# A change to a kernel

A Trainium2 kernel in raw Bass. Each change is traced through the code before it is run; then its result is given, and at the end why.

## The inputs

From the reference program:

~~~python
kernel_name = 'mk_seq_postln_d2_jaxref_r8_f668f7'
~~~

The reference program's inputs, by name, type and shape:

~~~text
L0_attn_inp: float32 [16, 256, 128]
L0_attn_W_in: float32 [128, 512]
L0_attn_conv_w: float32 [4, 1, 256]
L0_attn_conv_b: float32 [256]
L0_attn_W_x: float32 [256, 32]
L0_attn_W_dt: float32 [256, 256]
L0_attn_b_dt: float32 [256]
L0_attn_W_out: float32 [256, 128]
L0_attn_A: float32 [256, 16]
L0_attn_D: float32 [256]
L0_ffn_w_gate: float32 [352, 128]
L0_ffn_w_up: float32 [352, 128]
L0_ffn_w_down: float32 [128, 352]
L1_attn_Wq: float32 [128, 128]
L1_attn_Wk: float32 [128, 128]
L1_attn_Wv: float32 [128, 128]
L1_attn_Wo: float32 [128, 128]
L1_attn_lambda_q1: float32 [8]
L1_attn_lambda_k1: float32 [8]
L1_attn_lambda_q2: float32 [8]
L1_attn_lambda_k2: float32 [8]
L1_attn_ln_w: float32 [16]
L1_attn_ln_b: float32 [16]
L1_ffn_k0: bool [256, 512]
L1_ffn_k1: bool [512, 512]
L1_ffn_k2: bool [512, 128]
L1_ffn_s0: float32 []
L1_ffn_s1: float32 []
L1_ffn_s2: float32 []
~~~

## The kernel

This version passes the check below. Parts that the changes do not touch are left out, as marked.

~~~python
import math
from contextlib import ExitStack
import concourse.bass as bass
from concourse import mybir
ALU = mybir.AluOpType
ACT = mybir.ActivationFunctionType
AX = mybir.AxisListType
F32 = mybir.dt.float32
BF16 = mybir.dt.bfloat16
I32 = mybir.dt.int32
U8 = mybir.dt.uint8
P = 128
BATCH, SEQ, DM = 16, 256, 128
TILES = BATCH * SEQ // P
# ... lines 15 to 33 left out
ATT_COLS, ATT_N = layout([
    ("wqkv", 3 * DM), ("wo", DM), ("cos", 2 * DM), ("sin", 2 * DM), ("lam", 32), ("lnwc", 1), ("lnbc", 1),
# ... lines 36 to 41 left out
def wait(eng, sem, value):
    if not (isinstance(value, int) and value <= 0):
        eng.wait_ge(sem, value)
def min_group(a, b):
    return min(a, b) if isinstance(a, int) else a
# ... lines 47 to 109 left out
def mamba_phase(nc, k):
# ... lines 111 to 117 left out
    with ctx:
# ... lines 119 to 134 left out
        xT = sb("xT", [P, 2, SEQ + 3])
# ... lines 136 to 167 left out
        xT_ready = sem("xT_ready")
# ... lines 169 to 217 left out
        def _(dve):
# ... lines 219 to 264 left out
            nc.vector.memset(xT[:], 0.0).then_inc(zeros_ready, 1)
# ... lines 266 to 309 left out
        def _(act):
            def took_xT(m):
                act.wait_ge(x_turned, m + 1)
                nc.scalar.activation(xT[:, :, 1:SEQ + 1], pp[0][:].rearrange("p (a b) -> p a b", a=2),
                                     ACT.Copy).then_inc(xT_ready, 1)
            def took_z(m, c):
                act.wait_ge(z_done, CH * m + c + 1)
                nc.scalar.activation(zraw[:, c], pp[c][:], ACT.Copy).then_inc(z_took, 1)
# ... lines 318 to 328 left out
            def took_bc(m):
                act.wait_ge(bc_done, m + 1)
                wait(act, bc_out, 16 * m)
                nc.scalar.activation(bcs[:], pp[0][0:2 * NS, :], ACT.Copy).then_inc(bc_took, 1)
# ... lines 333 to 347 left out
            def decays(n, i):
# ... lines 349 to 353 left out
                if before[0] >= 0 and not POOL_C[before[1]]:
                    act.wait_ge(hcd_ready, on_dve(before[0], before[1] + 1))
                    nc.scalar.activation(dA[g % RA][:, :, 0:1], zero[:], ACT.Copy)
# ... lines 357 to 386 left out
            nc.scalar.activation(wz[:], pp[1][:, DI:2 * DI], ACT.Copy).then_inc(wz_ready, 1)
# ... lines 388 to 444 left out
        def _(pe):
            def mm(out, lhsT, rhs, start=True, stop=True):
                return nc.tensor.matmul(out, lhsT, rhs, start=start, stop=stop)
# ... lines 448 to 452 left out
            def conv(m, c):
                pe.wait_ge(xT_ready, m + 1)
                wait(pe, z_took, CH * m)
                for t in range(TAPS):
                    last = mm(pp[c][:], wk[:, t, P * c:P * c + P], xT[:, :, t:t + SEQ], t == 0, t == TAPS - 1)
                last.then_inc(conv_done, 1)
            def z_proj(m, c):
# ... lines 460 to 464 left out
                mm(pp[c][:], wz[:, P * c:P * c + P], xT[:, :, 1:SEQ + 1]).then_inc(z_done, 1)
            def bc_proj(m):
                pe.wait_ge(u_ready, CH * m + CH)
                for c in range(CH):
                    last = mm(pp[0][0:2 * NS, :], w_x[:, 2 * NS * c:2 * NS * c + 2 * NS], u[:, m % 2, c],
                              c == 0, c == CH - 1)
                last.then_inc(bc_done, 1)
            def dt_proj(m, mc):
                if mc:
                    pe.wait_ge(bc_took, m + 1)
                for c in range(CH):
                    last = mm(pp[1 - mc][:], w_dt[:, DI * c + P * mc:DI * c + P * mc + P], u[:, m % 2, c],
                              c == 0, c == CH - 1)
                last.then_inc(dt_done, 1)
            def accumulate(n, i):
# ... lines 480 to 487 left out
                if i in (SKIP_AT, SKIP_AT + 1):
                    mm(yac[c][:], diag[:, c], u[:, n % 2, c], False, False)
                mm(yac[c][:], ident, hC[:, g % RH], s == 0, s == NS - 1).then_inc(acc_done, 1)
            def project_out(m):
                pe.wait_ge(y_step, CH * m + CH)
                pe.wait_ge(sp_step, 7 * min(m + 2, GROUPS - 1) + 2)
                for j in range(GT):
                    for c in range(CH):
                        last = mm(pp[1][:, P * j:P * j + P], yg[:, c, P * j:P * j + P],
# ... lines 497 to 520 left out
            mm(pp[1][:], center[:], w_in).then_inc(wcent_done, 1)
# ... lines 522 to 536 left out
def ffn_phase(nc, k):
# ... lines 538 to 540 left out
    with ctx:
# ... lines 542 to 587 left out
        def has(n, lag):
            return not isinstance(n, int) or 0 <= n + lag < GROUPS
        block = ctx.enter_context(nc.Block())
        @block.sync
        def _(sp):
# ... lines 593 to 603 left out
            for slot in range(ATT_RING):
                sp.dma_start(k.vx[:, slot].rearrange("p t h c -> p t (h c)"),
# ... lines 606 to 659 left out
        def _(act):
            for n, dst in enumerate((wgT, wuT)):
                act.wait_ge(w_turned, n + 1)
                nc.scalar.activation(dst[:], (gp[0], up[0])[n][:, 0:HID], ACT.Copy).then_inc(w_copied, 1)
            act.wait_ge(w_turned, 3)
            for c, (_, rows) in enumerate(HC):
                last = nc.scalar.activation(wdT[0:rows, c, :], tx[0:rows, P * c:P * c + P], ACT.Copy)
# ... lines 667 to 670 left out
            def body(n):
# ... lines 672 to 687 left out
                if has(n, -1):
                    for j in range(GT):
# ... lines 690 to 693 left out
                        nc.scalar.activation(hqT[:, j % 2, 0:full], src[:, 0:full], ACT.Copy)
                        rows = HC[-1][1]
                        nc.scalar.activation(hqT[0:rows, j % 2, full], src[0:rows, full], ACT.Copy).then_inc(h_copied, 1)
                if has(n, 1):
                    act.wait_ge(x_turned, n + 2)
                    wait(act, up_ready, GT * (n + 1))
                    nc.scalar.activation(xqT[:], tx[:], ACT.Copy).then_inc(x_copied, 1)
# ... lines 701 to 757 left out
def attention_phase(nc, k):
    NH, HD, MAPS, VW = HEADS, 8, 2 * HEADS, 16
    TS = SEQ // P
# ... lines 761 to 768 left out
    with ctx:
# ... lines 770 to 780 left out
        wqkv, wo = col("wqkv"), col("wo")
# ... lines 782 to 785 left out
        neg_lam = sb("neg_lam", [P, 1])
        wo_w = sb("wo_w", [P, DM])
        lnb = sb("lnb", [P, P])
        xin = sb("xin", [P, TS, P])
        xT = sb("xT", [P, SEQ])
        qkv = sb("qkv", [P, 2, TS, 3 * P])
        rc = sb("rc", [P, TS, 2 * P])
        rs = sb("rs", [P, TS, 2 * P])
        rot = sb("rot", [P, TS, 2 * P])
        qkT = sb("qkT", [P, 2 * SEQ])
        part = sb("part", [P, 3, 2, SEQ], BF16)
        res = sb("res", [P, 2 * SEQ])
        nm = sb("nm", [P, 2, TS, MAPS])
        nmr = sb("nmr", [P, 2, TS, MAPS])
        nmp = sb("nmp", [P, TS, 8, MAPS], BF16)
        nmT = sb("nmT", [3 * MAPS, SEQ], BF16)
        pT = sb("pT", [P, NH, 2, TS, SEQ])
        pvT = sb("pvT", [P, HG, 2 * SEQ])
        rec = sb("rec", [P, HG, TS * GM])
        av = sb("av", [P, TS, HG, 2, GH * VW])
        o = sb("o", [P, TS * NH, VW])
        osq = sb("osq", [P, TS * NH, VW])
        ms = sb("ms", [P, TS * NH])
        eps = sb("eps", [P, TS * NH])
        ms_eps = sb("ms_eps", [P, TS * NH])
        rms = sb("rms", [P, TS * NH])
        on = sb("on", [P, TS, P])
        oT = sb("oT", [P, SEQ])
        r = sb("r", [P, TS, P])
        stats = sb("stats", [P, TS, 6])
        mv = sb("mv", [P, TS, 2])
        veps = sb("veps", [P, TS])
        rstd = sb("rstd", [P, TS])
        nmean = sb("nmean", [P, TS])
        shift = sb("shift", [P, TS])
        neg_one = sb("neg_one", [P, TS])
        scaled = sb("scaled", [P, TS, P])
        s1 = [ps(f"s1{i}", [P, 2, SEQ]) for i in range(2)]
        s2 = [ps(f"s2{i}", [P, TS, SEQ]) for i in range(2)]
        pv = [ps(f"pv{g}", [P, 2, SEQ]) for g in range(HG)]
        ma = ps("ma", [P, 512])
        mb = ps("mb", [P, 512])
        const_ready = sem("const_ready")
        eps_ready = sem("eps_ready")
        lam_chain = sem("lam_chain")
        x_ready = sem("x_ready")
        x_turned = sem("x_turned")
        xT_ready = sem("xT_ready")
        qkv_done = sem("qkv_done")
        qkv_ready = sem("qkv_ready")
        rope = sem("rope")
        v_ready = sem("v_ready")
        qk_turned = sem("qk_turned")
        split_a = sem("split_a")
        split_p = sem("split_p")
        parts_out = sem("parts_out")
        q_in = sem("q_in")
        s1_ready = sem("s1_ready")
        max_ready = sem("max_ready")
        nm_chain = sem("nm_chain")
        nm_turned = sem("nm_turned")
        nmT_ready = sem("nmT_ready")
        nm_in = sem("nm_in")
        s2_ready = sem("s2_ready")
        exp_ready = sem("exp_ready")
        pv_done = sem("pv_done")
        pv_copied = sem("pv_copied")
        pv_turned = sem("pv_turned")
        left = sem("left")
        o_ready = sem("o_ready")
        osq_ready = sem("osq_ready")
        ms_ready = sem("ms_ready")
        rms_chain = sem("rms_chain")
        on_ready = sem("on_ready")
        o_turned = sem("o_turned")
        oT_ready = sem("oT_ready")
        out_done = sem("out_done")
        r_ready = sem("r_ready")
        stat_chain = sem("stat_chain")
        rstd_ready = sem("rstd_ready")
# ... lines 866 to 872 stand in the diff
            with eng.Fori(0, (LAST + 1 - FIRST) // RING) as i:
                for d in range(RING):
                    body(RING * i + d + FIRST, (d + FIRST) % RING)
            for n in range(LAST + 1, BATCH + 3):
                body(n, n % RING)
        def has(n, lag):
            return not isinstance(n, int) or 0 <= n + lag < BATCH
        block = ctx.enter_context(nc.Block())
        @block.sync
        def _(sp):
            def body(n, slot):
                m, s = n + 3, (slot + 3) % RING
                if has(n, 3):
                    sp.wait_ge(split_p, 2 * m + 2)
                    for i in range(2):
                        sp.dma_start(k.parts[i].rearrange("a p t -> p a t"), part[:, :, i, :]).then_inc(parts_out, 16)
                if has(n, 1):
                    sp.wait_ge(nmT_ready, n + 2)
                    for a in range(3):
                        sp.dma_start(qs[MROW + a:MROW + a + 1, (slot + 1) % RING],
                                     nmT[MAPS * a:MAPS * a + MAPS, :]).then_inc(nm_in, 16)
                if has(n, 3):
                    sp.wait_ge(parts_out, 32 * m + 32)
                    q3 = k.parts[0].rearrange("a (d m) t -> (a d) (m t)", m=MAPS)
                    k3 = k.parts[1].rearrange("a (d m) t -> d a (m t)", m=MAPS)
                    sp.dma_start(qs[0:ROWS, s].rearrange("r m t -> r (m t)"),
                                 q3.unsqueeze(1).broadcast_to([3 * HD, 3, MAPS * SEQ])).then_inc(q_in, 16)
                    for a in range(3):
                        sp.dma_start(ks[24 * a:24 * a + 24, s].rearrange("r m t -> r (m t)"), k3).then_inc(q_in, 16)
            blocks(sp, body)
        @block.vector
        def _(dve):
            nc.vector.memset(nmp[:], 0.0).then_inc(const_ready, 1)
            nc.vector.memset(lnb[:], 1.0 - LAM0).then_inc(const_ready, 1)
            dve.wait_ge(k.aprm_loaded, 16)
            lam = col("lam").rearrange("p (a d) -> p a d", a=4)
            nc.vector.tensor_tensor(lam4[:], lam[:, 0:4:2, :], lam[:, 1:4:2, :], ALU.mult).then_inc(lam_chain, 1)
            dve.wait_ge(lam_chain, 1)
            nc.vector.tensor_reduce(lam2[:], lam4[:], AX.X, ALU.add).then_inc(lam_chain, 1)
            nc.vector.tensor_scalar(wo_w[:], wo, col("lnwc"), 1.0 - LAM0, ALU.mult, ALU.mult).then_inc(const_ready, 1)
            dve.wait_ge(const_ready, 2)
            nc.vector.tensor_scalar(lnb[:], lnb[:], col("lnbc"), None, ALU.mult).then_inc(const_ready, 1)
            dve.wait_ge(lam_chain, 3)
            nc.vector.scalar_tensor_tensor(out=neg_lam[:], in0=lam2[:, 0:1], scalar=-1.0, in1=lam2[:, 1:2],
                                           op0=ALU.mult, op1=ALU.add).then_inc(lam_chain, 1)
            dve.wait_ge(lam_chain, 4)
            nc.vector.tensor_scalar(neg_lam[:], neg_lam[:], -LAM0, None, ALU.add).then_inc(lam_chain, 1)
            dve.wait_ge(lam_chain, 5)
            dve.wait_ge(const_ready, 4)
            def row_max(m, slot, i):
                q, pair = divmod(i, MAPS // 2)
                dve.wait_ge(s1_ready, MAPS * m + i + 1)
                if i == 0:
                    wait(dve, nm_chain, 5 * (m - 1))
                nc.vector.tensor_reduce(nm[:, slot % 2, q, 2 * pair:2 * pair + 2], s1[i % 2][:], AX.X, ALU.max,
                                        negate=True).then_inc(max_ready, 1)
            def split_max(m, slot, step):
                b = 5 * m
                src = nm[:, slot % 2]
                if step == 0:
                    dve.wait_ge(max_ready, MAPS * m + MAPS)
                    wait(dve, nm_turned, m)
                    nc.vector.tensor_copy(nmp[:, :, 0], src).then_inc(nm_chain, 1)
                    dve.wait_ge(nm_chain, b + 1)
                    nc.vector.tensor_tensor(nmr[:, 0], src, nmp[:, :, 0], ALU.subtract).then_inc(nm_chain, 1)
                else:
                    dve.wait_ge(nm_chain, b + 2)
                    nc.vector.tensor_copy(nmp[:, :, 1], nmr[:, 0]).then_inc(nm_chain, 1)
                    dve.wait_ge(nm_chain, b + 3)
                    nc.vector.tensor_tensor(nmr[:, 1], nmr[:, 0], nmp[:, :, 1], ALU.subtract).then_inc(nm_chain, 1)
                    dve.wait_ge(nm_chain, b + 4)
                    nc.vector.tensor_copy(nmp[:, :, 2], nmr[:, 1]).then_inc(nm_chain, 1)
            def leave(m, g):
                dve.wait_ge(pv_turned, HG * m + g + 1)
                src = pv[g][:].rearrange("p e t -> p (e t)").rearrange("p (a b) -> p a b", b=32)
                nc.vector.reciprocal(rec[:, g], src[:, :, VW]).then_inc(left, 1)
                dve.wait_ge(left, 4 * m + 2 * g + 1)
                nc.vector.tensor_tensor(av[:, :, g].rearrange("p q e (j v) -> p q (e j) v", v=VW),
                                        src[:, :, 0:VW].rearrange("p (q a) v -> p q a v", q=TS),
                                        rec[:, g].rearrange("p (q a) -> p q a", q=TS).unsqueeze(3).broadcast_to(
                                            [P, TS, GM, VW]), ALU.mult).then_inc(left, 1)
            def difference(m):
                dve.wait_ge(left, 4 * m + 4)
                wait(dve, osq_ready, m)
                pairs = av[:].rearrange("p q g e v -> p (q g) e v")
                nc.vector.scalar_tensor_tensor(out=o[:].rearrange("p (a j) v -> p a (j v)", j=GH), in0=pairs[:, :, 1],
                                               scalar=neg_lam[:, 0:1], in1=pairs[:, :, 0],
                                               op0=ALU.mult, op1=ALU.add).then_inc(o_ready, 1)
            def mean_square(m):
                dve.wait_ge(osq_ready, m + 1)
                wait(dve, rms_chain, 2 * m)
                nc.vector.tensor_reduce(ms[:], osq[:], AX.X, ALU.add).then_inc(ms_ready, 1)
            def head_norm(m):
                dve.wait_ge(rms_chain, 2 * m + 2)
                wait(dve, o_turned, m)
                nc.vector.tensor_tensor(on[:].rearrange("p q (h v) -> p (q h) v", v=VW), o[:],
                                        rms[:].unsqueeze(2).broadcast_to([P, TS * NH, VW]), ALU.mult).then_inc(on_ready, 1)
            def residual(m):
                wait(dve, norm_chain, m)
                dve.wait_ge(out_done, m + 1)
                nc.vector.tensor_tensor(r[:], k.x_all[:, bass.ds(TS * m, TS), :],
                                        ma[:, 0:SEQ].rearrange("p (a b) -> p a b", a=TS), ALU.add).then_inc(r_ready, 1)
                dve.wait_ge(r_ready, m + 1)
                layer_norm_stats(dve, nc, r, stats, mv, veps, stat_chain, 3 * m)
                nc.vector.tensor_scalar(veps[:], mv[:, :, 1], LN_EPS, None, ALU.add).then_inc(stat_chain, 1)
            def body(n, slot):
                for u in range(MAPS):
                    if u >= DELAY and has(n, 2):
                        row_max(n + 2, slot + 2, u - DELAY)
                    if u < DELAY and has(n, 1):
# ... lines 983 to 995 stand in the diff
                    if u == 15 and has(n, -2):
                        residual(n - 2)
            blocks(dve, body)
        @block.gpsimd
        def _(pool):
            nc.gpsimd.memset(eps[:], 1e-8).then_inc(eps_ready, 1)
            nc.gpsimd.memset(neg_one[:], -1.0).then_inc(eps_ready, 1)
            pool.wait_ge(eps_ready, 2)
            pool.wait_ge(k.const_loaded, 16 * k.const_loads)
            pool.wait_ge(k.aprm_loaded, 16)
            def copy_x(m):
                nc.gpsimd.tensor_copy(xin[:], k.x_all[:, bass.ds(TS * m, TS), :]).then_inc(x_ready, 1)
            def rotate(m, s):
                b = 4 * m
                qk = qkv[:, s % 2, :, 0:2 * P]
                pool.wait_ge(qkv_ready, 2 * m + 2)
                for t in range(TS):
                    last = nc.gpsimd.tensor_tensor(rc[:, t].rearrange("p (a c) -> p a c", a=2),
                                                   qk[:, t].rearrange("p (a c) -> p a c", a=2),
                                                   cos[:, t].unsqueeze(1).broadcast_to([P, 2, P]), ALU.mult)
                last.then_inc(rope, 1)
                for h in range(2):
                    for t in range(TS):
                        dst = rs[:, t].rearrange("p (a two c) -> p a two c", two=2, c=MAPS)[:, :, h]
                        src = qk[:, t].rearrange("p (a two c) -> p a two c", two=2, c=MAPS)[:, :, 1 - h]
                        fac = sin[:, t].rearrange("p (a two c) -> p a two c", two=2, c=MAPS)[:, :, h]
                        for z in range(2):
                            last = nc.gpsimd.tensor_tensor(dst[:, 4 * z:4 * z + 4], src[:, 4 * z:4 * z + 4], fac, ALU.mult)
                    last.then_inc(rope, 1)
                pool.wait_ge(rope, b + 3)
                wait(pool, qk_turned, m)
                nc.gpsimd.tensor_tensor(rot[:], rc[:], rs[:], ALU.add).then_inc(rope, 1)
            def values(m, s):
                for t in range(TS):
                    last = nc.gpsimd.tensor_copy(vx[:, s, t, :, 0:VW],
                                                 qkv[:, s % 2, t, 2 * P:3 * P].rearrange("p (h v) -> p h v", v=VW))
                last.then_inc(v_ready, 1)
            def residual_high(m):
                pool.wait_ge(split_a, 3 * m + 2)
                nc.gpsimd.tensor_tensor(res[:], qkT[:], part[:, 0].rearrange("p a t -> p (a t)"),
                                        ALU.subtract).then_inc(split_p, 1)
            def residual_middle(m):
                pool.wait_ge(split_a, 3 * m + 3)
                pool.wait_ge(split_p, 2 * m + 1)
                wait(pool, pv_done, HG * (m - 3))
                wait(pool, x_turned, min_group(m + 2, BATCH))
                nc.gpsimd.tensor_tensor(part[:, 2].rearrange("p a t -> p (a t)"), res[:],
                                        part[:, 1].rearrange("p a t -> p (a t)"), ALU.subtract).then_inc(split_p, 1)
            def normalize(m):
                pool.wait_ge(stat_chain, 3 * m + 3)
                nc.gpsimd.tensor_tensor(rstd[:], veps[:], k.neg_half[:, 0:TS], ALU.pow).then_inc(norm_step, 1)
                nc.gpsimd.tensor_tensor(nmean[:], mv[:, :, 0], neg_one[:], ALU.mult).then_inc(norm_step, 1)
                pool.wait_ge(norm_step, 4 * m + 2)
                nc.gpsimd.tensor_tensor(shift[:], nmean[:], rstd[:], ALU.mult).then_inc(norm_step, 1)
                nc.gpsimd.tensor_tensor(scaled[:], r[:], rstd[:].unsqueeze(2).broadcast_to([P, TS, P]),
                                        ALU.mult).then_inc(norm_step, 1)
                pool.wait_ge(norm_step, 4 * m + 4)
                nc.gpsimd.tensor_tensor(k.x_all[:, bass.ds(TS * m, TS), :], scaled[:],
                                        shift[:].unsqueeze(2).broadcast_to([P, TS, P]), ALU.add).then_inc(norm_chain, 1)
            def body(n, slot):
                if has(n, -3):
                    normalize(n - 3)
                if has(n, 3):
                    residual_high(n + 3)
                    residual_middle(n + 3)
                    values(n + 3, (slot + 3) % RING)
                elif has(n, 5):
                    wait(pool, x_turned, n + 5)
                if has(n, 5):
                    copy_x(n + 5)
                if has(n, 4):
                    rotate(n + 4, slot)
                if has(n, -1):
                    m = n - 1
                    pool.wait_ge(ms_ready, m + 1)
                    nc.gpsimd.tensor_tensor(ms_eps[:], ms[:], eps[:], ALU.add).then_inc(rms_chain, 1)
                    pool.wait_ge(rms_chain, 2 * m + 1)
                    wait(pool, on_ready, m)
                    nc.gpsimd.tensor_tensor(rms[:], ms_eps[:], k.neg_half[:, 0:TS * NH], ALU.pow).then_inc(rms_chain, 1)
            blocks(pool, body)
            pool.wait_ge(norm_chain, BATCH)
        @block.scalar
        def _(act):
            act.wait_ge(lam_chain, 2)
            nc.scalar.activation(lam2[:], lam2[:], ACT.Exp).then_inc(lam_chain, 1)
            def copy_sums(m, g):
                act.wait_ge(pv_done, HG * m + g + 1)
                wait(act, pv_turned, HG * (m - 1) + g + 1)
                nc.scalar.activation(pvT[:, g], pv[g][:].rearrange("p e t -> p (e t)"), ACT.Copy).then_inc(pv_copied, 1)
            def body(n, slot):
                for u in range(MAPS):
                    if has(n, 0):
                        i = MAPS * n + u
                        act.wait_ge(s2_ready, i + 1)
# ... lines 1090 to 1124 stand in the diff
                    if u == 11 and has(n, -1):
                        m = n - 1
                        act.wait_ge(o_ready, m + 1)
                        wait(act, ms_ready, m)
                        nc.scalar.activation(osq[:], o[:], ACT.Square, scale=VW ** -0.5).then_inc(osq_ready, 1)
                    if u == 13 and has(n, 0):
                        copy_sums(n, 0)
            blocks(act, body)
        @block.tensor
        def _(pe):
            ident = k.ident[:]
            pe.wait_ge(k.identb_loaded, 16)
            pe.wait_ge(const_ready, 4)
            pe.wait_ge(k.const_loaded, 16 * k.const_loads)
            pe.wait_ge(k.aprm_loaded, 16)
            def mm(out, lhsT, rhs, start=True, stop=True):
                return nc.tensor.matmul(out, lhsT, rhs, start=start, stop=stop)
            def scores(n, slot, u):
                i = MAPS * n + u
                wait(pe, exp_ready, i - 1)
                for t in range(TS):
                    last = mm(s2[u % 2][:, t], ks[0:KROWS, slot, u, P * t:P * t + P], qs[0:KROWS, slot, u])
                last.then_inc(s2_ready, 1)
            def maxima(m, s, i):
                q, pair = divmod(i, MAPS // 2)
                if i == 0:
                    pe.wait_ge(q_in, 64 * (m + 1))
                wait(pe, max_ready, MAPS * m + i - 1)
                for e in range(2):
                    c = 2 * pair + e
                    last = mm(s1[i % 2][:, e], qs[0:ROWS, s % RING, c, P * q:P * q + P], ks[0:ROWS, s % RING, c])
                last.then_inc(s1_ready, 1)
            def weighted(m, s, g, t):
                if t == 0:
                    pe.wait_ge(exp_ready, MAPS * m + GM * (g + 1))
                    if g == 0:
                        pe.wait_ge(v_ready, m + 1)
                    wait(pe, left, 4 * (m - 1) + 2 * g + 2)
                for j in range(GH):
                    last = mm(pv[g][32 * j:32 * j + 32], vx[:, s, t, GH * g + j], pT[:, GH * g + j, :, t],
                              t == 0, t == TS - 1)
                if t == TS - 1:
                    last.then_inc(pv_done, 1)
            def turn_sums(m, g):
                pe.wait_ge(pv_copied, HG * m + g + 1)
                dst = pv[g][:].rearrange("p e t -> p (e t)")
                for q in range(TS):
                    for e in range(2):
                        at = SEQ * q + P * e
                        last = nc.tensor.transpose(dst[:, at:at + P], pvT[:, g, SEQ * e + P * q:SEQ * e + P * q + P], ident)
                last.then_inc(pv_turned, 1)
            def body(n, slot):
                for u in range(MAPS):
                    if has(n, 0):
                        if u == 0:
                            pe.wait_ge(nm_in, 48 * (n + 1))
                        scores(n, slot, u)
                    if u >= DELAY and has(n, 2):
                        maxima(n + 2, slot + 2, u - DELAY)
                    if u < DELAY and has(n, 1):
                        maxima(n + 1, slot + 1, MAPS - DELAY + u)
                    if u == 0 and has(n, 3):
                        m = n + 3
                        pe.wait_ge(rope, 4 * m + 4)
                        wait(pe, oT_ready, min_group(n - 2, BATCH))
                        for a in range(2):
                            for t in range(TS):
                                at = SEQ * a + P * t
                                last = nc.tensor.transpose(mb[:, at:at + P], rot[:, t, P * a:P * a + P], ident)
# ... lines 1194 to 1227 stand in the diff
                        for t in range(TS):
                            last = nc.tensor.transpose(mb[:, P * t:P * t + P], on[:, t], ident)
                        last.then_inc(o_turned, 1)
                    if u in (10, 11) and has(n, 0):
                        weighted(n, slot, 0, u - 10)
                    if u in (12, 13) and has(n, -2):
                        t = u - 12
                        if t == 0:
                            pe.wait_ge(oT_ready, n - 1)
                            wait(pe, qkv_ready, min_group(2 * (n + 5), 2 * BATCH))
                            wait(pe, nmT_ready, min_group(n + 2, BATCH))
                            wait(pe, r_ready, n - 2)
                        mm(ma[:, P * t:P * t + P], lnb[:], wo, True, False)
                        last = mm(ma[:, P * t:P * t + P], oT[:, P * t:P * t + P], wo_w[:], False, True)
                        if t == TS - 1:
                            last.then_inc(out_done, 1)
                    if u == 14 and has(n, 0):
                        turn_sums(n, 0)
            blocks(pe, body)
def mlp_phase(nc, k, out):
    F = 512
    FC = F // P
    ctx = ExitStack()
    with ctx:
        def sb(name, shape, dt=F32):
            return ctx.enter_context(nc.sbuf_tensor("b_" + name, shape, dt))
        def ps(name, shape, dt=F32):
            return ctx.enter_context(nc.psum_tensor("b_" + name, shape, dt))
        def sem(name):
            return ctx.enter_context(nc.semaphore("b_" + name))
        class Split:
            def __init__(self, name, chunks, ring, slots):
                self.chunks, self.ring = chunks, ring
                self.full = sb(name + "_full", [P, ring, GTOK])
                self.rest = sb(name + "_rest", [P, ring, GTOK])
                self.parts = sb(name + "_parts", [P, slots, chunks, 3, GTOK], BF16)
                self.full_ready, self.high_ready, self.rest_ready, self.middle_ready, self.low_ready = (
                    sem(f"{name}_{x}") for x in ("full", "high", "rest", "middle", "low"))
        kb, scl = k.kb, k.scl
        scl2 = sb("scl2", [P, 2])
        w01 = sb("w01", [P, (1 + FC) * F + FC * DM], BF16)
        w0b = sb("w0b", [P, F], BF16)
        w0, w1 = w01[:, 0:F], w01[:, F:(1 + FC) * F]
        w2 = w01[:, (1 + FC) * F:]
        xin = sb("xin", [P, GT, P])
        X, H1, H2 = Split("x", 1, 1, 2), Split("h1", FC, 2, 2), Split("h2", FC, 2, 2)
        r = sb("r", [P, GT, DM])
        stats = sb("stats", [P, GT, 6])
        mv = sb("mv", [P, GT, 2])
        veps = sb("veps", [P, GT])
        rstd = sb("rstd", [P, GT])
        hp = [ps(f"hp{i}", [P, GTOK]) for i in range(4)]
        gp = [ps(f"gp{i}", [P, GTOK]) for i in range(2)]
        tp = ps("tp", [P, GTOK])
        op = ps("op", [P, GT, DM])
        w_ready = sem("w_ready")
        x_ready = sem("x_ready")
        x_turned = sem("x_turned")
        h1_done = sem("h1_done")
        h2_done = sem("h2_done")
        out_done = sem("out_done")
        r_ready = sem("r_ready")
        stat_chain = sem("stat_chain")
        rstd_ready = sem("rstd_ready")
        norm_chain = sem("norm_chain")
        stored = sem("stored")
        TILES_OF_BLOCK = ([(H1, 1, 0), (H1, 1, 1), (H2, 0, 0), (X, 2, 0), (H1, 1, 2), (H1, 1, 3)]
                          + [(H2, 0, f) for f in range(1, FC)])
        def blocks(eng, body):
            for n in range(-2, 2):
                body(n, n % 2)
            with eng.Fori(0, (GROUPS - 4) // 2) as i:
                body(2 * i + 2, 0)
                body(2 * i + 3, 1)
            for n in range(GROUPS - 2, GROUPS + 2):
                body(n, n % 2)
        def has(n, lag):
            return not isinstance(n, int) or 0 <= n + lag < GROUPS
        def late(n, p, i, lag):
            i -= lag
# ... lines 1308 to 1393 left out
        def _(act):
            act.wait_ge(w_ready, 3)
            def high(tile):
# ... lines 1397 to 1403 left out
                elif s is X:
                    act.wait_ge(x_turned, m + 1)
                    wait(act, X.rest_ready, m)
                    nc.scalar.activation(full_tile(X, c), tp[:], ACT.Copy).then_inc(X.full_ready, 1)
# ... lines 1408 to 1411 left out
                nc.scalar.activation(part_tile(s, p, c, 0), full_tile(s, c), ACT.Copy).then_inc(s.high_ready, 1)
            def middle(tile):
                s, m, p, c, at = tile
                act.wait_ge(s.rest_ready, at + 1)
                nc.scalar.activation(part_tile(s, p, c, 1), rest_tile(s, c), ACT.Copy).then_inc(s.middle_ready, 1)
# ... lines 1417 to 1426 left out
        def _(pe):
            pe.wait_ge(w_ready, 4)
            ident = k.ident[:]
            def mm(out, lhsT, rhs, start=True, stop=True):
                return nc.tensor.matmul(out, lhsT, rhs, start=start, stop=stop)
            def layer1(m, p, chunks):
                pe.wait_ge(X.low_ready, m + 1)
                for f in chunks:
                    wait(pe, H1.full_ready, FC * m + f - 1)
                    for a in range(3):
                        last = mm(gp[f % 2][:], w0[:, P * f:P * f + P], part_tile(X, p, 0, a), a == 0, a == 2)
                    last.then_inc(h1_done, 1)
            def layer2(n, p, f):
# ... lines 1440 to 1442 left out
                for c in range(FC):
                    for a in range(3):
                        last = mm(hp[f][:], w1[:, F * c + P * f:F * c + P * f + P], part_tile(H1, p, c, a),
                                  c == 0 and a == 0, c == FC - 1 and a == 2)
                last.then_inc(h2_done, 1)
            def layer3(m, p):
                pe.wait_ge(H2.low_ready, FC * m + FC)
                wait(pe, r_ready, m)
                for j in range(GT):
                    for c in range(FC):
                        for a in range(3):
                            last = mm(op[:, j], part_tile(H2, p, c, a)[:, P * j:P * j + P], w2[:, DM * c:DM * c + DM],
# ... lines 1455 to 1497 left out
        k.parts = nc.dram_tensor("parts", [2, 3, P, SEQ], BF16, kind="Internal").ap()
# ... lines 1499 to 1525 left out
def kernel(**inputs):
# ... lines 1527 to 1566 left out
    ablocks = {
        "wqkv": np.concatenate([by_dim(i[a + "Wq"]), by_dim(i[a + "Wk"]), i[a + "Wv"].T], axis=1),
# ... lines 1569 to 1593 left out
    out = nc.dram_tensor("out", (BATCH, SEQ, DM), F32, kind="ExternalOutput").ap()
# ... lines 1595 to 1597 left out
~~~

## The check

Each version is built for the chip and then run in the instruction-level simulator with its race detector on. The run must end, and the outputs must be finite and agree with the reference within bounds. A version can fail by a data race, a semaphore race, a deadlock, NaN or inf, wrong values, a read of memory that it has not written, or a refusal by the build. The simulator fills memory that was never written with NaN and refuses most reads of bytes that still belong to an earlier tile. The race detector takes semaphore waits and drains, with what follows from them, as order. Queue order serves between TensorE's matmuls and transposes, except in the row-tile case below; on another engine it does not order a compute instruction's write after an earlier compute instruction's read, whatever the distance. It also counts as data races, when nothing orders them, two engines on one PSUM bank and 32-partition quadrant, reads included; two matmuls from different row tiles of one tiling mode into one bank and quadrant; and two Pool instructions in which different Q7 cores both read or both write the same 16 partitions, the cores being counted from each operand's start partition. A wait on an engine's compute instruction covers its earlier compute instructions. Most reads of SBUF or PSUM bytes last written under another tensor's name are refused, padding included.

## Change 1, to the kernel above

~~~diff
--- before.py
+++ after.py
@@ -866,7 +866,7 @@
         norm_step = sem("norm_step")
         norm_chain = sem("norm_chain")
         FIRST, LAST = 3, BATCH - 6
-        DELAY = 2
+        DELAY = 3
         def blocks(eng, body):
             for n in range(-5, FIRST):
                 body(n, n % RING)
@@ -983,13 +983,13 @@
                         row_max(n + 1, slot + 1, MAPS - DELAY + u)
                     if u == 1 and has(n, -1):
                         leave(n - 1, 0)
-                    if u in (2, 3) and has(n, 1):
-                        split_max(n + 1, slot + 1, u - 2)
-                    if u == 4 and has(n, -2):
+                    if u in (3, 4) and has(n, 1):
+                        split_max(n + 1, slot + 1, u - 3)
+                    if u == 5 and has(n, -2):
                         head_norm(n - 2)
-                    if u == 6 and has(n, -1):
+                    if u == 8 and has(n, -1):
                         leave(n - 1, 1)
-                    if u == 7 and has(n, -1):
+                    if u == 9 and has(n, -1):
                         difference(n - 1)
                     if u == 13 and has(n, -1):
                         mean_square(n - 1)
@@ -1090,35 +1090,35 @@
                         if u % GM == 0:
                             wait(act, pv_done, HG * (n - 1) + u // GM + 1)
                         nc.scalar.activation(pT[:, u // 2, u % 2], s2[u % 2][:], ACT.Exp, scale=float(HD) ** -0.25).then_inc(exp_ready, 1)
-                    if u == 1 and has(n, 3):
+                    if u == 0 and has(n, 3):
                         m = n + 3
                         act.wait_ge(qk_turned, m + 1)
                         wait(act, parts_out, 32 * m)
                         wait(act, split_p, 2 * m)
                         nc.scalar.activation(qkT[:], mb[:], ACT.Copy).then_inc(split_a, 1)
-                    if u == 2 and has(n, 3):
+                    if u == 1 and has(n, 3):
                         nc.scalar.activation(part[:, 0].rearrange("p a t -> p (a t)"), mb[:], ACT.Copy).then_inc(split_a, 1)
-                    if u == 3 and has(n, 4):
+                    if u == 2 and has(n, 4):
                         act.wait_ge(x_turned, n + 5)
                         wait(act, qkv_done, 2 * (n + 4))
                         nc.scalar.activation(xT[:], ma[:, 0:SEQ], ACT.Copy).then_inc(xT_ready, 1)
-                    if u == 4 and has(n, -1):
+                    if u == 3 and has(n, -1):
                         copy_sums(n - 1, 1)
-                    if u == 5 and has(n, 3):
+                    if u == 4 and has(n, 3):
                         act.wait_ge(split_p, 2 * (n + 3) + 1)
                         nc.scalar.activation(part[:, 1].rearrange("p a t -> p (a t)"), res[:], ACT.Copy).then_inc(split_a, 1)
-                    if u == 6 and has(n, 1):
+                    if u in (5, 6) and has(n, 4):
+                        m = n + 4
+                        t = u - 5
+                        act.wait_ge(qkv_done, 2 * m + t + 1)
+                        wait(act, v_ready, m - 1)
+                        nc.scalar.activation(qkv[:, slot % 2, t], (mb, ma)[t][:, 0:3 * P], ACT.Copy).then_inc(qkv_ready, 1)
+                    if u == 8 and has(n, 1):
                         m = n + 1
                         act.wait_ge(nm_turned, m + 1)
                         wait(act, nm_in, 48 * m)
                         nc.scalar.activation(nmT[:], ma[:].bitcast(BF16)[0:3 * MAPS, 0:SEQ], ACT.Copy).then_inc(nmT_ready, 1)
-                    if u in (7, 9) and has(n, 4):
-                        m = n + 4
-                        t = (u - 7) // 2
-                        act.wait_ge(qkv_done, 2 * m + t + 1)
-                        wait(act, v_ready, m - 1)
-                        nc.scalar.activation(qkv[:, slot % 2, t], (mb, ma)[t][:, 0:3 * P], ACT.Copy).then_inc(qkv_ready, 1)
-                    if u == 10 and has(n, -2):
+                    if u == 9 and has(n, -2):
                         act.wait_ge(o_turned, n - 1)
                         wait(act, out_done, n - 2)
                         nc.scalar.activation(oT[:], mb[:, 0:SEQ], ACT.Copy).then_inc(oT_ready, 1)
@@ -1194,34 +1194,32 @@
                         last.then_inc(qk_turned, 1)
                     if u in (1, 2) and has(n, -1):
                         weighted(n - 1, (slot - 1) % RING, 1, u - 1)
-                    if u == 2 and has(n, 4):
+                    if u == 1 and has(n, 4):
                         m = n + 4
                         pe.wait_ge(x_ready, m + 1)
                         wait(pe, r_ready, n - 2)
                         for t in range(TS):
                             last = nc.tensor.transpose(ma[:, P * t:P * t + P], xin[:, t], ident)
                         last.then_inc(x_turned, 1)
-                    if u == 5 and has(n, 1):
+                    if u in (4, 5) and has(n, 4):
+                        m = n + 4
+                        t = u - 4
+                        if t == 0:
+                            pe.wait_ge(xT_ready, m + 1)
+                            wait(pe, split_a, 3 * (n + 3) + 2)
+                        mm((mb, ma)[t][:, 0:3 * P], xT[:, P * t:P * t + P], wqkv).then_inc(qkv_done, 1)
+                    if u == 6 and has(n, -1):
+                        turn_sums(n - 1, 1)
+                    if u == 7 and has(n, 1):
                         pe.wait_ge(nm_chain, 5 * (n + 1) + 5)
-                        wait(pe, xT_ready, min_group(n + 5, BATCH))
+                        wait(pe, qkv_ready, min_group(2 * (n + 5), 2 * BATCH))
                         wait(pe, r_ready, n - 2)
                         mt = ma[:].bitcast(BF16)
                         for t in range(TS):
                             last = nc.tensor.transpose(mt[:, P * t:P * t + P],
                                                        nmp[:, t].rearrange("p a m -> p (a m)"), k.identb[:])
                         last.then_inc(nm_turned, 1)
-                    if u == 5 and has(n, -1):
-                        turn_sums(n - 1, 1)
-                    if u in (6, 8) and has(n, 4):
-                        m = n + 4
-                        t = (u - 6) // 2
-                        if t == 0:
-                            pe.wait_ge(xT_ready, m + 1)
-                            wait(pe, split_a, 3 * (n + 3) + 2)
-                        else:
-                            wait(pe, nmT_ready, n + 2)
-                        mm((mb, ma)[t][:, 0:3 * P], xT[:, P * t:P * t + P], wqkv).then_inc(qkv_done, 1)
-                    if u == 9 and has(n, -2):
+                    if u == 8 and has(n, -2):
                         pe.wait_ge(on_ready, n - 1)
                         wait(pe, qkv_ready, min_group(2 * (n + 4) + 1, 2 * BATCH))
                         wait(pe, split_a, min_group(3 * (n + 3) + 2, 3 * BATCH))
~~~

### Trace

1. Hunks.
- `DELAY` goes from 2 to 3: it sets when `maxima` and `row_max` start, on `s1[0..1]` and `nm`.
- DVE: `split_max` to u=3,4; `head_norm` to 5; `leave(n-1,1)` to 8; `difference` to 9. Touched: `nm`, `nmp`, `nmr`, `on`, `av`, `o`.
- ACT: `qkT` at u=0, `part[:,0]` at 1, `xT` at 2, `copy_sums(.,1)` at 3, `part[:,1]` at 4, `qkv` at 5,6, `nmT` at 8, `oT` at 9.
- PE: x transpose into `ma` at u=1; qkv matmuls at 4 (`mb`) and 5 (`ma`); `turn_sums(.,1)` at 6; nm transpose into `ma` at 7, now waiting `qkv_ready`; o transpose into `mb` at 8. Removed: the nm transpose's `xT_ready` wait and the qkv matmul's `nmT_ready` wait.

2. `DELAY`. MAPS is 2*HEADS; `u == 15` and `MAPS // 2` pairs fit 16. In body n, u=0,1,2 take i=13,14,15 of group n+1; u=3..15 take i=0..12 of group n+2. PE and DVE use the same constant. `s1[i % 2]` depends on i, not u, and `wait(pe, max_ready, MAPS * m + i - 1)` frees the buffer used two steps back. First trip: n=-2 gives group 0, i=0 at u=3. Last: n=13 gives group 15 i=0..12, n=14 the rest. `pe.wait_ge(q_in, 64 * (m + 1))` for m=n+2 is met by SP's body n-1. The counts hold.

3. `split_max(n+1, ., 0)` at u=3 needs `max_ready` 16(n+1)+16, and `row_max(n+1,15)` was issued at u=2. `row_max(n+2,0)` runs just ahead of it, but into the other `nm` parity. Its own slot was last read by group n, and `wait(dve, nm_chain, 5 * (m - 1))` = 5n+5 covers all five steps of that group. `nmp` is guarded by `nm_turned` >= n+1, from PE's body n-1.

4. `o` on DVE: `head_norm(n-2)` reads it at u=5 and `difference(n-1)` overwrites it at u=9. Queue order does not order that pair. `dve.wait_ge(left, 4 * m + 4)` waits on the last instruction of `leave(n-1,1)` at u=8, which follows `head_norm`, so the wait covers the read. The `av` rewrite by `leave(n,0)` in the next body follows u=13's `osq_ready` wait; `osq` itself waited for `o_ready` of `difference`.

5. `ma` in a middle body, n=5. At u=1 x(9) is transposed; `r_ready` >= 3 covers `residual(2)`. ACT reads at u=2. The u=5 matmul comes after `pe.wait_ge(xT_ready, m + 1)` = 10 at u=4. ACT reads `ma` at u=6, making `qkv_ready` 20. The nm transpose at u=7 waits 2*(5+5)=20. ACT reads at u=8; the output matmul at u=12 waits `nmT_ready` >= 7. Every reuse has a wait.

6. Does the removed `nmT_ready` wait leave an early hole? The u=12 wait needs `has(n, -2)`, absent for n=-1,0,1. In body n=-1, ACT reads `ma` for `nmT` at u=8, and body 0 transposes x(4) into `ma` at u=1. Before that, PE at u=0 executes `pe.wait_ge(nm_in, 48 * (n + 1))` = 48. The three DMAs behind that count were issued after `sp.wait_ge(nmT_ready, n + 2)` = 1. The same chain serves bodies 1 and 2.

7. Bodies -4 to -2 have no nm transpose, so its `qkv_ready` wait is missing too. Body -4's ACT reads `ma` at u=6; body -3's PE writes `ma` at u=1. PE's u=0 in body -3 has `pe.wait_ge(rope, 4 * m + 4)` = 4, and `rotate(0)` waited `qkv_ready` >= 2. That orders both `ma` and the `mb` write at u=0. Tail n>=12 has no x transpose, so dropping `xT_ready` loses nothing; min(2(n+5),32) is 32, reached in body 11.

8. `mb`, n=5: qk transposes at u=0 wait `oT_ready` >= 3, the previous body's read. ACT's two reads raise `split_a` to 26, and the u=4 matmul waits 3*8+2=26. ACT's read at u=5 gives `qkv_ready` 19; the o transpose at u=8 waits 2*9+1=19. In tail body 12, `split_a` is waited at min(47,48)=47, which is the second read of group 15. From 13 on there is no u=0 use, and the prior u=12 wait on `oT_ready` protects the bank. ACT reading one of `mb` and `ma` beside a PE write of the other is two banks: each is a full 2 KiB tensor.

9. SBUF reuse on ACT. `xT` at u=2 waits `qkv_done` 2(n+4), all earlier matmuls. `qkT` and `part` keep `parts_out` 32m and `split_p` 2m. `qkv[:, slot % 2]` keeps `v_ready` m-1, Pool's `values(n+2)`, which follows `rotate(n+2)` on Pool. `oT` keeps `out_done`. `pvT` keeps `pv_turned`.

10. Deadlock question. `scores` waits `exp_ready` i-1, so PE may be one step ahead of ACT. ACT u=0 waits PE u=0's `qk_turned`, which needs `rope` from Pool's body n-1. ACT 2 needs PE 1; ACT 3 needs PE 2 (`pv_done`); PE 4 needs ACT 1 and 2; ACT 5, 6 need PE 4, 5; PE 6 needs ACT 3; PE 7 needs ACT 6 and DVE 4. Besides `v_ready` m-1, which ACT 5 already waited for, ACT 6 needs only `s2_ready` from PE's scores at u=6 and `qkv_done` from u=5, so PE 7 does not close a circle. ACT 8 needs PE 7, ACT 9 needs PE 8, and PE 8 needs DVE 5.

11. ACT u=4 waits `split_p` from `residual_high(n+3)`. Pool reaches it after `normalize(n-3)`, which needs DVE u=15 of body n-1, and that needs PE u=13 of that body. `residual_middle` then needs `split_a` 3m+3 (ACT 4), `pv_done` 2n (PE 2) and `x_turned` n+5 (PE 1). All lie earlier. PE 1's `x_ready` n+5 comes from `copy_x(n+4)` in Pool's body n-1.

12. DVE 8 needs `pv_turned` from PE 6. PE's maxima at u=11 need `row_max` i=6 at DVE 9, before `difference`. ACT 11 needs DVE 9. No edge points forward into a circle. Start-up: body -4 has nonpositive counts skipped, x(0) copied in Pool's body -5, then PE 1, ACT 2, PE 4 and 5, ACT 5 and 6, `rotate(0)`.

13. DMA reuse: `qs`, `ks` slot n+3 are refilled only after `split_p`, hence after `pv_done` 2n at PE u=2, past `scores(n-1)` and all older maxima. Operand forms are unchanged; `(mb, ma)[t]` and `u - 5` stay in range. RING is in left-out lines; the main loop's even slots are as before.

14. Weighing. No fault is found. The riskiest access is the x transpose into `ma` at u=1 in bodies 0 to 2, without the old `nmT_ready` wait; `pe.wait_ge(nm_in, 48 * (n + 1))` closes it. The forecast is a pass.

Verdict before the run: it passes the check (chance of passing: 91 in 100).

### Result

The version failed with a data race.

~~~text
RaceCondition: Single-core race (core 0)
WRITE(parts) without proper synchronization with prior op READ(parts) that updates a_q_in to 16, but this WRITE only waited on a_q_in >= 0. Both are SDMA packets (numbered per (queue, engine) ring, over the whole run, in the order their producers registered them): prior is packets on HWDGE queue of SP (qSPDynamicHW) engines 0,1,2,3,4,5,6,7,8,9,10,11 (#89 on engine 0); current is packets on HWDGE queue of SP (qSPDynamicHW) engines 0,1,2,3,4,5,6,7,8,9,10,11,12,13,14,15 (#93 on engine 0): the two DMAs spray these bytes over their engines differently (or the simulator does not know which engine mo [cut]
Prior Instruction I-5616 :  SP DMACopy wait:S[a_parts_out]>=32 out=[dt.bfloat16@qs_set:[[16384, 72], [1, 1], [1, 4096]]] in=[dt.bfloat16@parts_set:[[4096, 24], [0, 3], [1, 4096]]] queue=qSPDynamicHW mode=Copy oob_is_err=True cce_op=AluOpType.bypass single_packet=False ant_dge_precooked=False  update:S[a_q_in]+=16
Current Instruction I-5621 :  SP DMACopy wait:S[a_split_p]>=4 out=[dt.bfloat16@parts_set:[[256, 128], [32768, 3], [1, 256]]] in=[dt.bfloat16@a_part_set:[[1536, 128], [512, 3], [1, 256]]] queue=qSPDynamicHW mode=Copy oob_is_err=True cce_op=AluOpType.bypass single_packet=False ant_dge_precooked=True  update:S[a_parts_out]+=16
~~~

## Why change 1 failed

Another version passed the same check. Against the failing version:

~~~diff
--- before.py
+++ after.py
@@ -1038,6 +1038,7 @@
                 pool.wait_ge(split_a, 3 * m + 3)
                 pool.wait_ge(split_p, 2 * m + 1)
                 wait(pool, pv_done, HG * (m - 3))
+                wait(pool, q_in, 64 * m)
                 wait(pool, x_turned, min_group(m + 2, BATCH))
                 nc.gpsimd.tensor_tensor(part[:, 2].rearrange("p a t -> p (a t)"), res[:],
                                         part[:, 1].rearrange("p a t -> p (a t)"), ALU.subtract).then_inc(split_p, 1)
~~~

SP writes `k.parts` for group m after only `sp.wait_ge(split_p, 2 * m + 2)`. It never waits for the `q_in` DMAs that read group m-1 out of the same DRAM tensor. The order came indirectly, through `wait(pool, x_turned, min_group(m + 2, BATCH))` in `residual_middle`.

With `DELAY = 2`, PE in body n=m-3 ran `maxima(n + 2, ...)` at u=2. Its `pe.wait_ge(q_in, 64 * (m + 1))` there means 64m in the write's m. Only then came the x transpose that raises `x_turned` to m+2. The change moves that wait to u=3 and the transpose to u=1, so `x_turned` no longer implies `q_in`.

From n=0 a second path remains: ACT's u=4 `s2_ready` wait covers PE's u=3 `q_in` wait before `split_a` reaches 3m+3. Bodies -2 and -1 have no scores. The message shows m=1 (`a_split_p]>=4`): I-5621 writes while I-5616 may still read group 0. Group 2 in body -1 is likewise open (not run).

The repair's `wait(pool, q_in, 64 * m)` precedes the last `split_p` increment. Four DMAs of 16 make 64 per group, so it cures the race. The Trainium skill's DMA page says nothing orders DMAs across the 16 engines; the message shows 12 engines against 16. A chip could therefore read overwritten data.

The trace in hindsight. Step 13, "DMA reuse: `qs`, `ks` slot n+3", checked only the SBUF destinations. Step 9 covered `part`, the source, through `parts_out`. No step asked who orders a new write of `k.parts` after the old `q3` and `k3` reads, although that DRAM tensor has no group index and is rewritten for every group.

Step 2 quoted `pe.wait_ge(q_in, 64 * (m + 1))` and tested only that the count is met. Step 11 noted that `x_turned` n+5 now comes from PE 1 and treated it only as a deadlock edge. Setting PE's u=1 beside the `q_in` wait at u=3 would have shown the lost order, and running body -2 with m=1 would have shown that no `s2_ready` path replaces it.

Step 14's "No fault is found" is thus false, and its riskiest access, `ma` in bodies 0 to 2, was not the one that failed.

To carry over. When a PE signal is moved ahead of a semaphore wait it used to follow, list every consumer that relied on that wait through the signal, DRAM staging buffers included. Test the prologue bodies separately, where other ordering paths are switched off.
